# A change to a kernel

A Trainium2 kernel in raw Bass. Each change is traced through the code before it is run; then its result is given, and at the end why.

## The inputs

From the reference program:

~~~python
kernel_name = 'mk_metaformer_d1_conv_nchw256_r2_3c3033'
~~~

The reference program's inputs, by name, type and shape:

~~~text
x: float32 [1, 128, 40, 40]
L0_conv_w_qkv: float32 [384, 128]
L0_conv_b_qkv: float32 [384]
L0_conv_w_proj: float32 [128, 128]
L0_conv_b_proj: float32 [128]
L0_ffn_router_w: float32 [8, 128]
L0_ffn_w1: float32 [8, 128, 128]
L0_ffn_b1: float32 [8, 128]
L0_ffn_w2: float32 [8, 128, 128]
L0_ffn_b2: float32 [8, 128]
~~~

## The kernel

This version passes the check below. Parts that the changes do not touch are left out, as marked.

~~~python
from contextlib import ExitStack
import numpy as np
import concourse.bass as bass
from concourse import mybir
F32 = mybir.dt.float32
I32 = mybir.dt.int32
ALU = mybir.AluOpType
ACT = mybir.ActivationFunctionType
AX = mybir.AxisListType.X
C = 128
HEADS = 8
HC = C // HEADS
SZ = 40
L = SZ * SZ
K = 17
PAD = K // 2
K2 = K * K
PS = SZ + 2 * PAD
IMG = 3168
IMGP = PS + IMG
SLAB = (PS + 1) * K
NU = 9
# ... lines 23 to 25 left out
NZK, NZV = 4, 4
SKEW = 1079
BIG = 1e30
Q = 400
NQ = L // Q
NB = 3
NC3 = 3 * C + K
# ... lines 33 to 45 stand in the diff
TS = TW // HC
NPS = TS + 1
PW, PL = 34, 8
PN = PL + PW * SZ + 4
NR = 23
E8 = 8
TT = 100
NT = L // TT
# ... lines 54 to 58 left out
def consts():
    s, _, base = lanes()
    p = np.arange(C)
    r, hs = s % HC, s // HC
# ... lines 63 to 76 left out
    t["ident"] = p[:, None] == np.arange(2 * C)[None] % C
    l = base[:, None] + np.arange(4)[None]
# ... lines 79 to 88 stand in the diff
    t["row_of"] = np.arange(NR)[None] == (p // 8 + p % 8)[:, None]
    t["head_of"] = head[:, None] == p[None] // HC
# ... lines 91 to 94 left out
    off, at, parts = 0, {}, []
# ... lines 96 to 118 left out
def turns(x):
    olds = [x - 2, x - 1] if x >= 2 else [x - 1]
# ... lines 121 to 127 stand in the diff
        def sem(name):
            return ctx.enter_context(nc.semaphore(name))
        def dram(name, n):
            return nc.dram_tensor(name, [n], F32, kind="Internal")
        def v(t, off, *dims, parts=C, p0=0):
            pitch = t[:].ap[0][0]
            return bass.AP(t[:].tensor, t[:].offset + p0 * pitch + off, [[pitch, parts]] + [list(d) for d in dims])
        def dv(t, off, *dims):
            return bass.AP(t[:].tensor, off, [list(d) for d in dims])
        con = sb("con", CTAB.shape[1])
        def cv(name, *dims, off=0, parts=C):
# ... lines 139 to 150 stand in the diff
        skb = sb("skb", 2 * NU * C)
# ... lines 152 to 183 stand in the diff
        epst = sb("epst", 2)
        stat = sb("stat", 2 * NT)
        hb = [v((kimg, vimg)[e // 4], e % 4 * Q, (1, Q)) for e in range(E8)]
        hw = [v(scn, i * Q, (1, Q)) for i in range(2)]
        combt = sbd
# ... lines 189 to 207 stand in the diff
        S = {n: sem(n) for n in names}
        zstored = [sem(f"zstored{i}") for i in range(2)]
        zskewed = [sem(f"zskewed{i}") for i in range(2)]
# ... lines 211 to 219 stand in the diff
            if not ROT or K * y // C != K * ROT[-1][0] // C:
# ... lines 221 to 227 stand in the diff
            eng.dma_start(dv(zsl, zrow(b), (SLAB, C), (1, SLAB)), src[:]).then_inc(done, 16)
        def load_skewed(eng, b, dst, off, done):
            eng.dma_start(v(dst, off, (1, SKEW)),
                          dv(zsl, zrow(b) - FRONT, (SLAB + 1, C), (1, SKEW))).then_inc(done, 16)
        def images_out(eng, img, d, done):
            eng.dma_start(dv(d, 0, (IMGP, C), (1, IMGP)), img[:]).then_inc(done, 16)
            eng.dma_start(dv(d, C * IMGP, (IMGP, 2 * HC), (1, IMGP)), v(img, 0, (1, IMGP), parts=2 * HC)).then_inc(done, 16)
        def images_in(eng, d, before, own, done):
            n = 8 * NCC
            eng.dma_start(v(before, 0, (1, GIMG), parts=n),
                          dv(d, (2 * HC + 1) * IMGP + 17 * PS + K + 1 - HC, (IMGP + 1, NCC), (HC * IMGP, 8), (1, GIMG))
# ... lines 239 to 244 stand in the diff
            return v(slabs, 2 * Q * e + Q * j, (1, Q))
        def weight_last(e):
# ... lines 247 to 249 left out
        def bands(x):
            full, split = halves_of(x)
            todo = []
# ... lines 253 to 261 left out
        mm = nc.tensor.matmul
        NROUTE = 26
        @block.sync
        def _(sp):
# ... lines 266 to 268 left out
            sp.dma_start(wk[:], wk_t).then_inc(S["w_kv"], 16)
            sp.dma_start(wv[:], wv_t).then_inc(S["w_kv"], 16)
            sp.dma_start(bk2[:], bkv).then_inc(S["w_kv"], 16)
            sp.dma_start(bp[:], bproj).then_inc(S["w_late"], 16)
            sp.dma_start(wp[:], wp_t).then_inc(S["w_late"], 16)
            sp.dma_start(rw[:], rw_t).then_inc(S["w_late"], 16)
            sp.dma_start(b1s[:], b1_t).then_inc(S["w_late"], 16)
            sp.dma_start(b2s[0:E8, :], b2).then_inc(S["w_late"], 16)
# ... lines 277 to 284 stand in the diff
            def zk_load(n):
                sp.wait_ge(zstored[n & 1], 16 * (n // 2 + 1))
# ... lines 287 to 301 stand in the diff
            sp.wait_ge(S["zslab"], NZK)
            for i in range(2):
# ... lines 304 to 312 stand in the diff
                    sp.wait_ge(skewv[x & 1], 16 * ((x - NZV) // 2 + 1))
                store_slab(sp, NZK + x % NZV, uv[x & 1], stored[x & 1])
# ... lines 315 to 344 stand in the diff
                    sp.wait_ge(S["kt_turned"], 36)
                    sp.wait_ge(S["vim_out"], 32)
                    sp.wait_ge(S["zt_ready"], 3 * NZK)
                    images_in(sp, vimd, gv, gv_own, S["vim_in"])
            sp.wait_ge(S["gv_ready"], 1)
            sp.dma_start(v(w1s, 0, (C, E8), (1, C)), w1.rearrange("e d f -> d e f")).then_inc(S["w_late"], 16)
            sp.dma_start(v(w2s, 0, (C, E8), (1, C)), w2.rearrange("e d f -> d e f")).then_inc(S["w_late"], 16)
            sp.wait_ge(S["fd_ready"], SZ)
# ... lines 353 to 375 left out
        def _(pool):
            gp = nc.gpsimd
            gp.memset(pm[0][:], 0.0).then_inc(S["zero_buf"], 1)
            gp.memset(kimg[:], 0.0).then_inc(S["zero_img"], 1)
            gp.memset(vimg[:], 0.0).then_inc(S["zero_img"], 1)
            pool.wait_ge(S["x_in"], 16 * NQ)
            pool.dma_start(con[:], ctab).then_inc(S["consts"], 16)
            gp.memset(pm[1][:], 0.0).then_inc(S["zero_buf"], 1)
            for i in range(2):
                gp.memset(sk[i][:], 0.0).then_inc(S["zero_buf"], 1)
            for i in range(2):
                gp.memset(v(sv[i], SKEW, (1, NU * C - SKEW)), 0.0).then_inc(S["zero_buf"], 1)
# ... lines 388 to 393 stand in the diff
                for dst, d0, a, n, b in bands(x):
                    gp.tensor_tensor(v((wb, wsplit)[dst][x & 1], TW * (a - d0), (2 * TW, n), (8, 4), (1, 8)),
                                     cv("band", (8, n), (K, 4), (1, 8), off=BOFF - 7 + x + 4 * a - HB * b),
# ... lines 397 to 437 stand in the diff
                                     v(gv_own, 0, (1, GIMG), parts=8 * NCC), ALU.subtract).then_inc(S["gv_ready"], 1)
            for k in range(NQ):
                pool.wait_ge(S["y_evac"], k + 1)
                gp.tensor_tensor(xln[:, k * Q:(k + 1) * Q], xln[:, k * Q:(k + 1) * Q],
                                 tok[:, k * Q:(k + 1) * Q], ALU.add).then_inc(S["y_sum"], 1)
        def norm_scalar(act, n0, src, dst, eps):
# ... lines 444 to 447 left out
            act.wait_ge(S["var_ready"], n0 // NQ + 1)
            nc.scalar.activation(v(stat, 0, (1, NT), parts=TT), bank(0, (1, NT), parts=TT), ACT.Sqrt,
                                 bias=epst[0:TT, eps:eps + 1]).then_inc(S["std_ready"], 1)
        @block.scalar
        def _(act):
            act.dma_start(wq2[:, 0:C], wq_t).then_inc(S["w_q"], 16)
# ... lines 454 to 460 stand in the diff
            act.wait_ge(S["w_kv"], 48)
            def image(dst, b, ready, copied):
                act.wait_ge(S["zero_img"], b + 1)
                for k in range(NQ):
                    act.wait_ge(S[ready], k + 1)
                    nc.scalar.activation(v(dst, (PAD + 1 + 10 * k) * PS + PAD, (PS, 10), (1, SZ)),
                                         bank(k, (SZ, 10), (1, SZ)), ACT.Identity,
                                         bias=bk2[:, b:b + 1]).then_inc(S[copied], 1)
            def slab_of(img, x, dst):
                return nc.scalar.activation(v(dst, 0, (K, PS + 1), (1, K)), v(img, x, (PS, PS + 1), (1, K)), ACT.Copy)
            def zslab(n):
                act.wait_ge(S["k_copied"], NQ)
                if n >= 2:
                    act.wait_ge(zstored[n & 1], 16 * (n // 2))
                slab_of(kimg, K * ZORDER[n], uv[n & 1]).then_inc(S["zslab"], 1)
            def slab(x):
                if x < 2:
                    act.wait_ge(zstored[x & 1], 32)
                else:
                    act.wait_ge(stored[x & 1], 16 * (x // 2))
# ... lines 481 to 494 stand in the diff
                    w = (4, 4, 1)[g] * C
                    if ZORDER[n]:
                        dst = [v(zt, (ZORDER[n] - 1) * NU * C + 4 * g * C, (1, w))]
                    else:
                        dst = [v(kt[i], 4 * g * C, (1, w)) for i in range(2)]
# ... lines 500 to 528 stand in the diff
                for g in range(NB):
                    act.wait_ge(S["shifted"], NB * x + g + 1)
                    a = g * NC3
                    nc.scalar.activation(v(ex[x & 1], a, (1, NC3)), v(scn, (x & 1) * NB * NC3 + a, (1, NC3)), ACT.Exp,
                                         scale=-1.0, bias=lowest[:, NB * (x & 1) + g:NB * (x & 1) + g + 1],
                                         accum_out=den[:, NB * x + g:NB * x + g + 1]).then_inc(S["exps"], 1)
# ... lines 535 to 580 left out
        def _(pe):
            pe.wait_ge(S["const_set"], 4)
            norm_tensor(pe, 0, xt, lambda k: [(S["x_in"], 16 * NQ)])
            pe.wait_ge(S["w_kv"], 48)
            for k in range(NQ):
# ... lines 586 to 601 stand in the diff
                              xln[:, y * SZ:(y + 1) * SZ], start=True, stop=True, skip_group_check=True)
                last.then_inc(S["qy_ready"], 1)
            pe.wait_ge(S["qy_copied"], NQ)
            for k in range(NQ):
                pe.wait_ge(S["v_copied"], k + 1)
                for x in range(10 * k, 10 * k + 10):
                    last = mm(bank(k, (1, SZ), off=SZ * (x % 10)), cv("ident", (1, C), off=C - x), v(qy, x, (SZ, SZ)),
                              start=True, stop=True, skip_group_check=True)
                last.then_inc(S["qr_ready"], 1)
# ... lines 611 to 662 stand in the diff
                        pe.wait_ge(S["kh_zero"], 2)
                        pe.wait_ge(S["w_ready"], bands_until(x))
                        pe.wait_ge(S["inj_ready"], x + 1)
                    if x >= 1:
                        pe.wait_ge(S["shifted"], NB * (x - 1) + g + 1)
                    def score(i, n, w, first):
                        b = NTW * g + i + n
                        mm(bank(g, (1, NC3), parts=TW, p0=TW * i), w, v((kt, kh)[b & 1][x & 1], b // 2 * C, (1, NC3)),
                           start=first, stop=False, skip_group_check=True)
# ... lines 672 to 678 stand in the diff
                    for i in twice:
                        score(i, 2, v(wsplit[x & 1], (NTW * g + i - split[0]) * TW, (1, TW)), False)
# ... lines 681 to 683 left out
            def turn_probs(x):
                if x >= 1:
                    pe.wait_ge(S["masked"], x)
                for g in range(NB):
                    pe.wait_ge(S["exps"], NB * x + g + 1)
                    for lw in range(3):
                        nc.tensor.transpose(bank(3 + lw, (8, HC), (7, 8), off=C * g + 7),
                                            v(ex[x & 1], g * NC3 + lw * C, (1, C)), cv("ident", (1, C)))
                for g in range(NB):
# ... lines 693 to 698 stand in the diff
                pe.wait_ge(skewv[x & 1], 16 * (x // 2 + 1))
                if x >= 1:
                    pe.wait_ge(S["o_used"], x)
                parts = [(u, i, *touched_tile(u, i)) for u in range(NU) for i in range(NTW) if touched_tile(u, i)]
                for u, i, a, z in parts:
                    at0 = PL + PW * a + 8 * u + TS * i - 1 - a
                    final = not any(q[0] > u and q[1] == i for q in parts)
                    last = mm(bank(6, (1, NPS * (z - a)), off=NPS * a, parts=TW, p0=TW * i),
                              v(sv[x & 1], u * C + TW * i, (1, TW)),
# ... lines 708 to 716 stand in the diff
                if 0 <= i - 1 < SZ:
                    turn_probs(i - 1)
                if 0 <= i - 2 < SZ:
                    products(i - 2)
            pe.wait_ge(S["shifted"], NB * SZ)
            pe.wait_ge(S["masked"], SZ)
            pe.wait_ge(S["o_used"], SZ)
# ... lines 724 to 727 left out
            for cc in range(NCC):
                n = live(cc)
                for k in range(NQ):
                    pe.wait_ge(S["vprod"], NQ * cc + k + 1)
                    last = mm(bank(4 + k, (1, Q)), cv("sel", (1, C), off=HC - 1 - cc, parts=n),
                              v(pr[cc & 1], k * Q, (1, Q), parts=n), start=(cc == 0), stop=(cc == NCC - 1),
                              skip_group_check=True)
# ... lines 735 to 737 left out
            for k in range(NQ):
                first = True
                for g, (a, z, o) in enumerate(RROWS):
                    lo, hi = max(a, 10 * k), min(z, 10 * k + 10)
                    if lo < hi:
                        last = mm(bank(k, (1, SZ * (hi - lo)), off=SZ * (lo - 10 * k)), cv("head_of"),
                                  v(rexp, SZ * (o + lo - a), (1, SZ * (hi - lo))), start=first,
                                  stop=not any(max(b[0], 10 * k) < min(b[1], 10 * k + 10) for b in RROWS[g + 1:]),
                                  skip_group_check=True)
                        first = False
# ... lines 748 to 776 left out
            def down(k, e, at):
# ... lines 778 to 784 left out
                mm(bank(4, (1, Q)), v(w2s, e * C, (1, C)), hw[e & 1], start=False, stop=(e == E8 - 1),
                   skip_group_check=True).then_inc(S["y_done"], 1)
# ... lines 787 to 822 left out
            nc.vector.tensor_tensor(dst[:, c], cen[:, c], bank(4 + k, (1, Q)), ALU.mult).then_inc(S["normed"], 1)
# ... lines 824 to 833 left out
        def _(dve):
            tt = nc.vector.tensor_tensor
# ... lines 836 to 839 left out
            dve.wait_ge(S["x_in"], 16 * NQ)
            norm_vector(dve, 0, xt, tok, xln, NQ)
# ... lines 842 to 847 stand in the diff
                                               v(bqr, 10 * k, (1, 10), (0, SZ)), ALU.mult, ALU.add
                                               ).then_inc(S["qy_copied"], 1)
            dve.wait_ge(S["zero_buf"], 10)
            for k in range(NQ):
# ... lines 852 to 888 stand in the diff
                        halves[0] += 1
                        dve.wait_ge(S["kt_half"], halves[0])
# ... lines 891 to 894 left out
            def shift(x, g):
                dve.wait_ge(S["scores_done"], NB * x + g + 1)
                if x >= 2:
                    dve.wait_ge(S["exps"], NB * (x - 2) + g + 1)
                i = NB * (x & 1) + g
                nc.vector.tensor_tensor_reduce(v(scn, i * NC3, (1, NC3)), bank(g, (1, NC3)), cv("pos"), 1.0, 3e38,
                                               ALU.add, ALU.min, lowest[:, i:i + 1]).then_inc(S["shifted"], 1)
            def weigh(x):
                dve.wait_ge(S["pt_done"], x + 1)
# ... lines 904 to 936 stand in the diff
            turn(1)
# ... lines 938 to 944 stand in the diff
                        shift(i, g)
                if i + 2 < SZ:
# ... lines 947 to 952 stand in the diff
            for cc in range(NCC):
# ... lines 954 to 1046 left out
def kernel(x, L0_conv_w_qkv, L0_conv_b_qkv, L0_conv_w_proj, L0_conv_b_proj,
# ... lines 1048 to 1050 left out
    x, wqkv, bqkv = np.asarray(x), np.asarray(L0_conv_w_qkv), np.asarray(L0_conv_b_qkv)
    p = np.arange(C)
# ... lines 1053 to 1066 stand in the diff
        "w1": t(np.asarray(L0_ffn_w1)), "b1_t": t(np.asarray(L0_ffn_b1).T),
        "w2": t(np.asarray(L0_ffn_w2)), "b2": t(np.asarray(L0_ffn_b2)),
# ... lines 1069 to 1076 left out
~~~

## The check

Each version is built for the chip and then run in the instruction-level simulator with its race detector on. The run must end, and the outputs must be finite and agree with the reference within bounds. A version can fail by a data race, a semaphore race, a deadlock, NaN or inf, wrong values, a read of memory that it has not written, or a refusal by the build. The simulator fills memory that was never written with NaN and refuses most reads of bytes that still belong to an earlier tile. The race detector takes semaphore waits and drains, with what follows from them, as order. Queue order serves between TensorE's matmuls and transposes, except in the row-tile case below; on another engine it does not order a compute instruction's write after an earlier compute instruction's read, whatever the distance. It also counts as data races, when nothing orders them, two engines on one PSUM bank and 32-partition quadrant, reads included; two matmuls from different row tiles of one tiling mode into one bank and quadrant; and two Pool instructions in which different Q7 cores both read or both write the same 16 partitions, the cores being counted from each operand's start partition. A wait on an engine's compute instruction covers its earlier compute instructions. Most reads of SBUF or PSUM bytes last written under another tensor's name are refused, padding included.

## Change 1, to the kernel above

~~~diff
--- before.py
+++ after.py
@@ -33,13 +33,21 @@
 KTW = NU * C + K
 GW = 26
 YP = SZ + 2 * 8 - 1
+NCC = HC - 1
 KH = SZ + 8
 BOFF = 80
 BW = 208
 HB = C // 2
 TKW = 216
 NSPLIT = 4
-NCC = HC - 1
+KIMX = PS * (PS + 1)
+NX = SZ + NCC - 1
+GX = NX * (PS + 1)
+GX0 = 21
+XC = 4
+NXC = SZ // XC
+XE = XC * SZ
+GROUPS = ((0, 4), (4, 8), (8, 12), (12, 15))
 GIMG = (SZ - 1) * PS + SZ + NCC
 TW = 32
 NTW = C // TW
@@ -79,10 +87,13 @@
     dy, dx = l // K - PAD, l % K - PAD
     y = np.arange(SZ)
     inside = lambda d: (y[None, None] + d[:, :, None] >= 0) & (y[None, None] + d[:, :, None] < SZ)
-    t["rm"], t["cm"] = inside(dy), inside(dx)
-    hot = (hs[:, None] == np.arange(8)[None]) & (r[:, None] != 0)
-    t["hot"] = hot
-    t["hot_rev"] = hot[:, ::-1]
+    first, second = (hs % 2 == 1) & (r != 0), (hs % 2 == 0) & (r != 0)
+    rows = inside(dy)
+    t["rm"] = np.concatenate([rows, rows[:, :1] * first[:, None, None], rows[:, :1] * second[:, None, None]], 1)
+    t["cm"] = np.concatenate([inside(dx), inside(dx)[:, :1], inside(dx)[:, :1]], 1)
+    t["hot_of"] = (p % 8)[:, None] == np.arange(8)[None]
+    yy = np.arange(NR)[None] == (p // 8 + p % 8)[:, None]
+    t["edge_y"] = np.stack([yy & (p % 8 == a)[:, None] for a in range(8)], 1)
     j = np.arange(NPS)[None, None] + TS * (p[:, None, None] // TW)
     yy = y[None, :, None]
     t["slot_o"] = (p[:, None, None] >= HC * (j - 1) + yy % HC) & (p[:, None, None] < HC * j + yy % HC)
@@ -121,7 +132,7 @@
     if len(olds) == 2 and olds[0] // K == olds[1] // K:
         return [("turn2", olds[0] % K, olds[0] // K)]
     return [("turn1", o % K, o // K) for o in olds]
-def program(nc, x_in, wq_t, wqr_t, wk_t, wv_t, wp_t, bq_rot, bq_s, bkv, bproj, rw_t, w1, b1_t, w2, b2, ctab, out):
+def program(nc, x_in, wq_t, wqr_t, wk_t, wv_t, wp_t, bq_rot, bq_n, bkv, bproj, rw_t, w1, b1_t, w2, b2, ctab, out):
     with ExitStack() as ctx:
         def sb(name, cols, dt=F32):
             return ctx.enter_context(nc.sbuf_tensor(name, [C, cols], dt))
@@ -139,12 +150,15 @@
             o, n = CAT[name]
             return v(con, o + off, *(dims or [(1, n)]), parts=parts)
         kimg, vimg = sb("kimg", IMGP), sb("vimg", IMGP)
-        xt, xln = sb("xt", L), sb("xln", L)
+        xt, xln = sb("xt", L), sb("xln", NCC * XE)
         qrot, sbd, ebd = sb("qrot", SZ * YP), sb("sbd", SZ * YP), sb("ebd", L)
-        wide = sb("wide", 2 * L)
+        wide = sb("wide", L + NX * SZ)
         frot = wide[:, 0:L]
         tok = frot
         lg = wide[:, L:2 * L]
+        dkx = wide[:, L:L + NX * SZ]
+        qn = frot
+        qb = xln
         qy = ebd
         den, rt = sb("den", SZ * NB), sb("rt", SZ * NB)
         uv = [sb(f"uv{i}", SLAB) for i in range(2)]
@@ -152,32 +166,31 @@
         sk = [skb[:, i * NU * C:(i + 1) * NU * C] for i in range(2)]
         zt = sb("zt", 3 * NU * C)
         slabs = sb("slabs", 2 * NU * C + 2 * KTW + 4 * 8 * KH + 2 * 8 * KH)
-        sv = [slabs[:, i * NU * C:(i + 1) * NU * C] for i in range(2)]
-        a0 = 2 * NU * C
-        kt = [slabs[:, a0 + i * KTW:a0 + (i + 1) * KTW] for i in range(2)]
-        a0 += 2 * KTW
-        wb = [slabs[:, a0 + i * 8 * KH:a0 + (i + 1) * 8 * KH] for i in range(2)]
-        wsplit = [slabs[:, a0 + (i + 2) * 8 * KH:a0 + (i + 3) * 8 * KH] for i in range(2)]
-        a0 += 4 * 8 * KH
-        inj = [slabs[:, a0 + i * 8 * KH:a0 + (i + 1) * 8 * KH] for i in range(2)]
+        kt = [slabs[:, i * KTW:(i + 1) * KTW] for i in range(2)]
+        a0 = 2 * KTW
+        sv = [slabs[:, a0 + i * NU * C:a0 + (i + 1) * NU * C] for i in range(2)]
+        a0 += 2 * NU * C
+        inj, wsplit, wb = [[slabs[:, a0 + (2 * j + i) * 8 * KH:a0 + (2 * j + i + 1) * 8 * KH] for i in range(2)]
+                           for j in range(3)]
         scn, exb = sb("scn", 2 * NB * NC3), sb("exb", 2 * NB * NC3)
         ex = [exb[:, i * NB * NC3:(i + 1) * NB * NC3] for i in range(2)]
         lowest = sb("lowest", 2 * NB)
         pm = [sb(f"pm{i}", PN) for i in range(2)]
-        mx = [sb(f"mx{i}", 4 * SZ) for i in range(2)]
-        hotp = [sb(f"hotp{i}", 8 * SZ) for i in range(2)]
+        mx = [sb(f"mx{i}", 6 * SZ) for i in range(2)]
+        pb = sb("pb", 2 * SZ)
         osel = sb("osel", NPS * SZ)
         prb = sb("prb", 2 * L)
         pr = [prb[:, i * L:(i + 1) * L] for i in range(2)]
         kh = [prb[:, i * KTW:(i + 1) * KTW] for i in range(2)]
+        kx = prb[:, 0:KIMX]
+        kprod, kacc = sb("kprod", NCC * XE), sb("kacc", 2 * XE)
+        gk = [[v(scn, i * GX0 * (PS + 1), (1, GX0 * (PS + 1))) for i in range(2)],
+              [v(sv[0], i * (GX - GX0 * (PS + 1)), (1, GX - GX0 * (PS + 1))) for i in range(2)]]
         wq2, wqr, wk, wv, wp = sb("wq2", 2 * C), sb("wqr", C), sb("wk", C), sb("wv", C), sb("wp", C)
-        qspread = [sv, kt]
-        prod = [pr[0], pr[1], ebd, pr[1]]
-        gk, gk_own = wide, scn
         gv, gv_own = zt, skb
         qhalf = kimg
         rexp = zt
-        bqr, bqs, bk2, bp = sb("bqr", SZ), sb("bqs", HC), sb("bk2", 2), sb("bp", 1)
+        bqr, bqn, bk2, bp = sb("bqr", SZ), sb("bqn", 1), sb("bk2", 2), sb("bp", 1)
         rw, b1s, b2s = sb("rw", E8), sb("b1s", E8), sb("b2s", C)
         w1s, w2s = sk
         mean_w = sb("mean_w", C)
@@ -189,19 +202,19 @@
         ps = ctx.enter_context(nc.psum_tensor("ps", [C, 8 * 512], F32))
         def bank(b, *dims, off=0, parts=C, p0=0):
             return v(ps, 512 * b + off, *dims, parts=parts, p0=p0)
-        kimd, vimd = dram("kimd", (C + 2 * HC) * IMGP), dram("vimd", (C + 2 * HC) * IMGP)
+        kimd, vimd = dram("kimd", (C + 2 * HC + 1) * KIMX), dram("vimd", (C + 2 * HC) * IMGP)
+        qd = dram("qd", C * L)
         zsl = dram("zsl", (NZK + NZV) * ZBUF + GAP)
         frd = dram("frd", 2 * C * L)
         combd = dram("combd", E8 * L)
         names = """x_in w_q w_kv w_late consts const_set zero_img zero_buf gaps_in
             mean_ready centred sq_ready var_ready std_ready rstd_ready rstd_spread normed
-            k_ready v_ready k_copied v_copied qt_ready qt_copied q_spread
+            k_ready v_ready k_copied v_copied qn_ready qn_copied qn_out
             bq_scaled qy_ready qy_copied qr_ready qr_copied
-            kim_out kim_in vim_out vim_in gk_ready gv_ready
+            kx_zero kx_copied kx_out vim_out vim_in dk_ready gv_ready qb_zero kmul kadd_part kadd_sum kadd
             zslab zt_ready zt_copied
-            pq_ready kprod kpair kacc sb_copied
             qhalf_in slab_copied w_ready inj_ready kt_half kt_turned scores_done shifted exps pt_done mask_ready masked
-            kh_zero hot eb_red av_done o_used fd_ready
+            kh_zero pb_masked eb_red av_done o_used fd_ready
             eb_perm vprod vacc rot_out nat_in zsum rden rexp_ready r_nat att_nat proj_done
             resid logit_ready route comb_ready comb_t comb_copied
             h_ready comb_out c_ready gelu_done weighted y_done y_evac y_sum out_sent""".split()
@@ -211,9 +224,11 @@
         stored = [sem(f"stored{i}") for i in range(2)]
         skewv = [sem(f"skewv{i}") for i in range(2)]
         kh_in = [sem(f"kh_in{i}") for i in range(2)]
+        gk_in = [sem(f"gk_in{i}") for i in range(2)]
+        q_in = [sem(f"q_in{i}") for i in range(len(GROUPS))]
         weights_in = [sem(f"weights_in{k}") for k in range(1, NQ)]
         block = ctx.enter_context(nc.Block())
-        ZORDER = (1, 2, 3, 0)
+        ZORDER = (0, 1, 2, 3)
         RROWS = ((0, 16, 0), (9, 32, 16), (25, 40, 39))
         ROT = []
         for y in range(SZ):
@@ -221,7 +236,7 @@
                 ROT.append([y, y])
             ROT[-1][1] = y + 1
         def zt_bank(n, g):
-            return (4, 4, 0, 3)[n] + g if n < 3 else (3, 0, 1)[g]
+            return 4 + (3 * n + g) % 4
         def zrow(b):
             return b * ZBUF + GAP
         def store_slab(eng, b, src, done):
@@ -239,6 +254,12 @@
                           ).then_inc(done, 16)
             eng.dma_start(v(own, 0, (1, GIMG), parts=n),
                           dv(d, K + 1 - HC, (IMGP + 1, NCC), (HC * IMGP, 8), (1, GIMG))).then_inc(done, 16)
+        def edges_in(eng, part):
+            a, n = ((0, GX0), (GX0, NX - GX0))[part]
+            for dst, row in zip(gk[part], (2 * HC + 1, 0)):
+                eng.dma_start(v(dst, 0, (1, n * (PS + 1)), parts=8 * NCC),
+                              dv(kimd, row * KIMX + (K + 1 - HC + a) * (PS + 1), (KIMX + PS + 1, NCC), (HC * KIMX, 8),
+                                 (1, n * (PS + 1)))).then_inc(gk_in[part], 16)
         def live(cc):
             return 8 * (NCC - cc)
         def weight_slab(j, e):
@@ -277,8 +298,6 @@
             sp.wait_ge(S["zero_buf"], 1)
             n = NZK + NZV + 1
             sp.dma_start(dv(zsl, 0, (ZBUF, n), (1, GAP)), v(pm[0], 0, (1, GAP), parts=n)).then_inc(S["gaps_in"], 16)
-            sp.wait_ge(S["k_copied"], NQ)
-            images_out(sp, kimg, kimd, S["kim_out"])
             def zk_store(n):
                 sp.wait_ge(S["zslab"], n + 1)
                 store_slab(sp, ZORDER[n], uv[n & 1], zstored[n & 1])
@@ -287,15 +306,33 @@
                 if n >= 2:
                     sp.wait_ge(S["zt_ready"], 3 * (n - 1))
                 load_skewed(sp, ZORDER[n], sk[n & 1], K * ZORDER[n], zskewed[n & 1])
+            def q_load(c, g):
+                if c == 0:
+                    sp.wait_ge(S["qb_zero"], 1)
+                    sp.wait_ge(S["qn_out"], 16)
+                else:
+                    sp.wait_ge(S["kmul"], 4 * (c - 1) + g + 1)
+                for cc in range(*GROUPS[g]):
+                    n = NCC - cc
+                    sp.dma_start(v(qb, cc * XE, (1, XE), parts=8 * n),
+                                 dv(qd, cc * L + c * XE, (0, n), (HC * L, 8), (1, XE))).then_inc(q_in[g], 16)
+            zk_store(0)
+            sp.wait_ge(S["kx_copied"], 1)
+            sp.dma_start(dv(kimd, 0, (KIMX, C), (1, KIMX)), kx).then_inc(S["kx_out"], 16)
+            sp.dma_start(dv(kimd, C * KIMX, (KIMX, 2 * HC + 1), (1, KIMX)), v(kx, 0, (1, KIMX), parts=2 * HC + 1)
+                         ).then_inc(S["kx_out"], 16)
             sp.wait_ge(S["zero_buf"], 4)
             sp.wait_ge(S["gaps_in"], 16)
-            sp.wait_ge(S["kim_out"], 32)
-            sp.wait_ge(S["normed"], NQ)
-            images_in(sp, kimd, gk, gk_own, S["kim_in"])
-            zk_store(0)
+            zk_load(0)
+            sp.wait_ge(S["qn_copied"], NQ)
+            sp.dma_start(dv(qd, 0, (L, C), (1, L)), qn).then_inc(S["qn_out"], 16)
             zk_store(1)
-            zk_load(0)
+            sp.wait_ge(S["kx_out"], 32)
+            edges_in(sp, 0)
             zk_load(1)
+            edges_in(sp, 1)
+            for g in range(len(GROUPS)):
+                q_load(0, g)
             zk_store(2)
             zk_store(3)
             sp.wait_ge(S["qr_copied"], NQ)
@@ -304,9 +341,9 @@
                 sp.dma_start(v(qhalf, 0, (1, SZ * YP), parts=HB, p0=HB * i), v(qrot, 0, (1, SZ * YP), parts=HB, p0=HB * (1 - i))
                              ).then_inc(S["qhalf_in"], 16)
             zk_load(2)
+            for g in range(len(GROUPS)):
+                q_load(1, g)
             zk_load(3)
-            sp.wait_ge(S["v_copied"], NQ)
-            images_out(sp, vimg, vimd, S["vim_out"])
             def store(x):
                 sp.wait_ge(S["slab_copied"], x + 1)
                 if x >= NZV:
@@ -315,30 +352,37 @@
             def load(x):
                 sp.wait_ge(stored[x & 1], 16 * (x // 2 + 1))
                 if x < 2:
-                    sp.wait_ge(S["pq_ready"], NQ * NCC)
+                    sp.wait_ge(S["dk_ready"], 2)
                 else:
                     sp.wait_ge(S["av_done"], x - 1)
                 load_skewed(sp, NZK + x % NZV, sv[x & 1], 0, skewv[x & 1])
             def half_blocks(x):
                 if x == 0:
-                    sp.wait_ge(S["zt_copied"], 3 * NZK)
-                    sp.wait_ge(S["kacc"], HC // 2)
+                    sp.wait_ge(S["zt_copied"], 3)
+                    sp.wait_ge(S["kx_out"], 32)
                 else:
                     sp.wait_ge(S["kt_turned"], x)
                 a, b = kh[x & 1], kt[x & 1]
                 sp.dma_start(v(a, 0, (1, KTW), parts=HB), v(b, 0, (1, KTW), parts=HB, p0=HB)).then_inc(kh_in[x & 1], 16)
                 sp.dma_start(v(a, 0, (1, KTW - C), parts=HB, p0=HB), v(b, C, (1, KTW - C), parts=HB)
                              ).then_inc(kh_in[x & 1], 16)
+            half_blocks(0)
+            half_blocks(1)
             store(0)
             store(1)
             load(0)
             load(1)
-            half_blocks(0)
-            half_blocks(1)
+            sp.wait_ge(S["v_copied"], NQ)
+            images_out(sp, vimg, vimd, S["vim_out"])
             for i in range(SZ):
                 if i + 2 < SZ:
                     store(i + 2)
                     half_blocks(i + 2)
+                if i == 0:
+                    q_load(2, 0)
+                c, g = divmod(i + 9, XC)
+                if c < NXC:
+                    q_load(c, g)
                 if 2 <= i:
                     load(i)
                 if i == SZ - 3:
@@ -388,6 +432,10 @@
                 gp.memset(v(kt[i], NU * C, (1, K)), 0.0).then_inc(S["zero_buf"], 1)
             gp.memset(qrot[:], 0.0).then_inc(S["zero_buf"], 1)
             gp.memset(sbd[:], 0.0).then_inc(S["zero_buf"], 1)
+            pool.wait_ge(S["var_ready"], 1)
+            gp.memset(kx, 0.0).then_inc(S["kx_zero"], 1)
+            pool.wait_ge(S["qy_ready"], NQ)
+            gp.memset(qb[:], 0.0).then_inc(S["qb_zero"], 1)
             def spread(x):
                 if x >= 2:
                     pool.wait_ge(S["scores_done"], NB * (x - 1))
@@ -397,41 +445,45 @@
                                      v((qrot, qhalf)[(a + b) & 1], x * YP + 4 * a, (8, n), (1, 4), (1, 8)), ALU.mult
                                      ).then_inc(S["w_ready"], 1)
             def boundary(x):
-                gp.tensor_tensor(v(inj[x & 1], 0, (8, KH), (1, 8)), cv("hot_rev", (0, KH), (1, 8)),
+                pool.wait_ge(S["kadd"], x // XC + 1)
+                gp.tensor_tensor(v(inj[x & 1], 0, (8, KH), (1, 8)), cv("hot_of", (0, KH), (1, 8)),
                                  v(sbd, x * YP, (1, KH), (1, 8)), ALU.mult).then_inc(S["inj_ready"], 1)
             def mask(x):
                 if x >= 2:
                     pool.wait_ge(S["masked"], x - 1)
-                gp.tensor_tensor(v(mx[x & 1], 0, (SZ, 4), (1, SZ)), cv("rm", (SZ, 4), (1, SZ)),
-                                 cv("cm", (SZ, 4), (0, SZ), off=x), ALU.mult).then_inc(S["mask_ready"], 1)
-            def pick(x):
-                pool.wait_ge(S["masked"], x + 1)
-                if x >= 2:
-                    pool.wait_ge(S["eb_red"], x - 1)
-                gp.tensor_tensor(v(hotp[x & 1], 0, (8 * HC, 2), (8, HC), (1, 8)),
-                                 v(pm[x & 1], PL, (HC * PW + 1, 2), (PW, HC), (1, 8)),
-                                 cv("hot", (0, 2), (0, HC), (1, 8)), ALU.mult)
-                gp.tensor_tensor(v(hotp[x & 1], 16 * HC, (8, 8), (1, 8)),
-                                 v(pm[x & 1], PL + 2 * (HC * PW + 1), (PW, 8), (1, 8)),
-                                 cv("hot", (0, 8), (1, 8)), ALU.mult).then_inc(S["hot"], 1)
+                gp.tensor_tensor(v(mx[x & 1], 0, (SZ, 6), (1, SZ)), cv("rm", (SZ, 6), (1, SZ)),
+                                 cv("cm", (SZ, 6), (0, SZ), off=x), ALU.mult).then_inc(S["mask_ready"], 1)
+            def boundary_mul(c, g):
+                a, z = GROUPS[g]
+                pool.wait_ge(q_in[g], 16 * (z - a) * (c + 1))
+                if g < 3:
+                    pool.wait_ge(S["kadd_sum"], 4 * (c - 1) + max(g, 1))
+                else:
+                    pool.wait_ge(S["kadd"], c)
+                n = 8 * NCC
+                gp.tensor_tensor(v(kprod, a * XE, (XE, z - a), (1, XE), parts=n), v(qb, a * XE, (XE, z - a), (1, XE), parts=n),
+                                 v(dkx, (c * XC + a) * SZ, (SZ, z - a), (1, XE), parts=n), ALU.mult).then_inc(S["kmul"], 1)
             pool.wait_ge(S["consts"], 16)
             pool.wait_ge(S["qr_copied"], NQ)
+            mask(0)
+            mask(1)
             pool.wait_ge(S["qhalf_in"], 32)
             spread(0)
             spread(1)
-            mask(0)
-            mask(1)
-            pool.wait_ge(S["sb_copied"], NQ)
+            pool.wait_ge(S["dk_ready"], 2)
             boundary(0)
             boundary(1)
+            boundary_mul(1, 0)
+            boundary_mul(1, 1)
             for i in range(SZ + 2):
                 if 2 <= i + 1 < SZ:
                     spread(i + 1)
                     boundary(i + 1)
                 if 2 <= i < SZ:
                     mask(i)
-                if 0 <= i - 2 < SZ:
-                    pick(i - 2)
+                c, g = divmod(i + 6, XC)
+                if (c, g) > (1, 1) and c < NXC:
+                    boundary_mul(c, g)
                 if i == SZ - 1:
                     pool.wait_ge(S["vim_in"], 32)
                     gp.tensor_tensor(v(gv, 0, (1, GIMG), parts=8 * NCC), v(gv, 0, (1, GIMG), parts=8 * NCC),
@@ -454,7 +506,7 @@
             act.dma_start(wq2[:, C:2 * C], wq_t).then_inc(S["w_q"], 16)
             act.dma_start(wqr[:], wqr_t).then_inc(S["w_q"], 16)
             act.dma_start(bqr[:], bq_rot).then_inc(S["w_q"], 16)
-            act.dma_start(bqs[:], bq_s).then_inc(S["w_q"], 16)
+            act.dma_start(bqn[:], bq_n).then_inc(S["w_q"], 16)
             act.wait_ge(S["const_set"], 4)
             nc.scalar.activation(stat[0:1, 0:1], epst[0:1, 1:2], ACT.Sqrt)
             norm_scalar(act, 0, tok, pr[0], 0)
@@ -481,14 +533,11 @@
                 slab_of(vimg, x, uv[x & 1]).then_inc(S["slab_copied"], 1)
             image(kimg, 0, "k_ready", "k_copied")
             zslab(0)
-            for k in range(NQ):
-                act.wait_ge(S["qt_ready"], k + 1)
-                nc.scalar.activation(v(ex[k // 2], (k % 2) * 4 * C, (1, 4 * C), parts=TT),
-                                     bank(4 + k, (1, 4 * C), parts=TT), ACT.Copy).then_inc(S["qt_copied"], 1)
+            zslab(1)
             image(vimg, 1, "v_ready", "v_copied")
-            zslab(1)
             act.wait_ge(S["v_copied"], NQ)
-            act.wait_ge(S["qt_copied"], NQ)
+            zslab(2)
+            zslab(3)
             def zt_copy(n):
                 for g in range(3):
                     act.wait_ge(S["zt_ready"], 3 * n + g + 1)
@@ -500,29 +549,10 @@
                     for d in dst:
                         last = nc.scalar.activation(d, bank(zt_bank(n, g), (1, w)), ACT.Copy)
                     last.then_inc(S["zt_copied"], 1)
-            for cc in range(NCC):
-                if cc >= 2:
-                    act.wait_ge(S["pq_ready"], NQ * (cc - 1))
-                for i in range(2):
-                    nc.scalar.activation(v(qspread[cc & 1][i], 0, (C, 8), (8, HC), (1, 8), parts=TT),
-                                         v(ex[i], cc, (C, 8), (0, HC), (HC, 8), parts=TT), ACT.Copy
-                                         ).then_inc(S["q_spread"], 1)
-                if cc == 1:
-                    zt_copy(0)
-                if cc == 2:
-                    zt_copy(1)
-                if cc == 4:
-                    zslab(2)
-                    zslab(3)
-                if cc == 10:
-                    slab(0)
-                    slab(1)
-            for k in range(NQ):
-                act.wait_ge(S["kacc"], HC // 2)
-                nc.scalar.mul(v(sbd, 7 + 10 * k, (1, 10), (YP, SZ)), bank(4 + k, (SZ, 10), (1, SZ)), -HC ** -0.5
-                              ).then_inc(S["sb_copied"], 1)
-            zt_copy(2)
-            zt_copy(3)
+            for n in range(NZK):
+                zt_copy(n)
+            slab(0)
+            slab(1)
             def exps(x):
                 if x >= 2:
                     act.wait_ge(S["pt_done"], x - 1)
@@ -586,16 +616,13 @@
                 pe.wait_ge(S["normed"], k + 1)
                 mm(bank(k, (1, Q)), wk[:], xln[:, k * Q:(k + 1) * Q], start=True, stop=True).then_inc(S["k_ready"], 1)
             pe.wait_ge(S["w_q"], 80)
-            for t in range(NT):
-                last = mm(bank(4 + t // 4, (1, C), off=C * (t % 4), parts=TT), xln[:, t * TT:(t + 1) * TT], wqr[:],
-                          start=True, stop=True, skip_group_check=True)
-                if t % 4 == 3:
-                    last.then_inc(S["qt_ready"], 1)
+            for k in range(NQ):
+                mm(bank(4 + k, (1, Q)), wqr[:], xln[:, k * Q:(k + 1) * Q], start=True, stop=True).then_inc(S["qn_ready"], 1)
             for k in range(NQ):
                 pe.wait_ge(S["k_copied"], k + 1)
                 mm(bank(k, (1, Q)), wv[:], xln[:, k * Q:(k + 1) * Q], start=True, stop=True).then_inc(S["v_ready"], 1)
             for k in range(NQ):
-                pe.wait_ge(S["qt_copied"], k + 1)
+                pe.wait_ge(S["qn_copied"], k + 1)
                 for y in range(10 * k, 10 * k + 10):
                     rho = K * y % C
                     last = mm(bank(4 + k, (1, SZ), off=SZ * (y % 10)), wq2[:, C - rho:2 * C - rho],
@@ -611,52 +638,22 @@
             def zturn(n):
                 pe.wait_ge(zskewed[n & 1], 16 * (n // 2 + 1))
                 for g in range(3):
-                    if n == 0:
-                        pe.wait_ge(S["qy_copied"], NQ)
-                    elif n == 1:
-                        pe.wait_ge(S["zt_copied"], 3)
-                    elif n == 2:
-                        pe.wait_ge(S["kprod"], NQ * NCC)
-                    else:
-                        pe.wait_ge(S["zt_copied"], (6, 7, 8)[g])
+                    if 3 * n + g >= 4:
+                        pe.wait_ge(S["zt_copied"], 3 * n + g - 3)
                     for i in range((4, 4, 1)[g]):
                         last = nc.tensor.transpose(bank(zt_bank(n, g), (1, C), off=i * C),
                                                    v(sk[n & 1], (4 * g + i) * C, (1, C)), cv("ident", (1, C)))
                     last.then_inc(S["zt_ready"], 1)
-            for cc in range(NCC + 3):
-                for k in range(NQ):
-                    if cc < NCC:
-                        if cc == 0:
-                            pe.wait_ge(S["qr_copied"], k + 1)
-                        else:
-                            pe.wait_ge(S["kprod"], NQ * (cc - 1) + k + 1)
-                        pe.wait_ge(S["q_spread"], 2 * cc + k // 2 + 1)
-                        for i in range(4):
-                            t = 4 * k + i
-                            last = nc.tensor.transpose(bank(k, (1, TT), off=TT * i, parts=live(cc)),
-                                                       v(qspread[cc & 1][t // 8], (t % 8) * C, (1, live(cc)), parts=TT),
-                                                       cv("ident", (1, TT), parts=TT))
-                        last.then_inc(S["pq_ready"], 1)
-                if cc in (0, 1):
-                    zturn(cc)
-                if cc >= 2:
-                    pair = cc // 2 - 1
-                    pe.wait_ge(S["kpair"], pair + 1)
-                    if pair == 0:
-                        pe.wait_ge(S["zt_copied"], 6)
-                    n = live(2 * pair)
-                    for k in (0, 1) if cc % 2 == 0 else (2, 3):
-                        last = mm(bank(4 + k, (1, Q)), cv("unperm", (1, C), parts=n),
-                                  v(prod[2 * pair & 3], k * Q, (1, Q), parts=n),
-                                  start=(pair == 0), stop=(2 * pair == NCC - 1), skip_group_check=True)
-                    if cc & 1:
-                        last.then_inc(S["kacc"], 1)
+            pe.wait_ge(S["qy_copied"], NQ)
+            for n in range(NZK):
+                zturn(n)
             def scores(x):
                 full, split = halves_of(x)
                 for g in range(NB):
                     if g == 0:
                         if x == 0:
-                            pe.wait_ge(S["zt_copied"], 3 * NZK)
+                            pe.wait_ge(S["zt_copied"], 3)
+                            pe.wait_ge(S["qr_copied"], NQ)
                         else:
                             pe.wait_ge(S["kt_turned"], x)
                         pe.wait_ge(kh_in[x & 1], 32 * (x // 2 + 1))
@@ -672,7 +669,7 @@
                     def join(i):
                         t = NTW * g + i
                         return mm(bank(g, (1, C), parts=TW, p0=TW * i), v(inj[x & 1], t * TW, (1, TW)),
-                                  cv("ident", (1, C)), start=False, stop=True, skip_group_check=True)
+                                  cv("unperm", (1, C)), start=False, stop=True, skip_group_check=True)
                     for i in range(NTW):
                         score(i, full[NTW * g + i], v(wb[x & 1], (NTW * g + i) * TW, (1, TW)), True)
                     twice = [t - NTW * g for t in split if t // NTW == g]
@@ -693,6 +690,11 @@
                     last = mm(bank(7, (2, HC), (1, 2), off=2 * HC * g + 1, parts=K),
                               v(ex[x & 1], g * NC3 + 3 * C, (1, K)), cv("ident", (8, HC), (1, 2), off=6),
                               start=True, stop=True, skip_group_check=True)
+                for g in range(NB):
+                    for i in range(NTW):
+                        last = mm(bank(7, (64, 2), (1, NR), off=128 + HC * g + 1, parts=TW, p0=TW * i),
+                                  v(ex[x & 1], g * NC3 + TW * i, (1, TW)), cv("edge_y", (1, 2 * NR), off=2 * NR * i),
+                                  start=(g == 0), stop=(g == NB - 1), skip_group_check=True)
                 last.then_inc(S["pt_done"], 1)
             def products(x):
                 pe.wait_ge(S["masked"], x + 1)
@@ -708,9 +710,6 @@
                               v(pm[x & 1], at0, (PW - 1, z - a), (1, NPS)),
                               start=(u == 0), stop=final, skip_group_check=True)
                 last.then_inc(S["av_done"], 1)
-            pe.wait_ge(S["sb_copied"], NQ)
-            zturn(2)
-            zturn(3)
             for i in range(SZ + 2):
                 if i < SZ:
                     scores(i)
@@ -842,6 +841,15 @@
             dve.wait_ge(S["w_q"], 80)
             nc.vector.tensor_scalar(bqr[:], bqr[:], -HC ** -0.5, None, ALU.mult).then_inc(S["bq_scaled"], 1)
             dve.wait_ge(S["bq_scaled"], 1)
+            dve.wait_ge(S["normed"], NQ)
+            for k in range(NQ):
+                dve.wait_ge(S["qn_ready"], k + 1)
+                nc.vector.tensor_scalar(v(qn, 10 * k, (1, 10), (SZ, SZ)), bank(4 + k, (SZ, 10), (1, SZ)), bqn[:, 0:1],
+                                        -HC ** -0.5, ALU.add, ALU.mult).then_inc(S["qn_copied"], 1)
+            dve.wait_ge(S["k_copied"], NQ)
+            dve.wait_ge(S["kx_zero"], 1)
+            nc.vector.tensor_copy(v(kx, PAD * (PS + 1) + PAD + 1, (PS + 1, SZ), (1, SZ)),
+                                  v(kimg, (PAD + 1) * PS + PAD, (1, SZ), (PS, SZ))).then_inc(S["kx_copied"], 1)
             for k in range(NQ):
                 dve.wait_ge(S["qy_ready"], k + 1)
                 nc.vector.scalar_tensor_tensor(v(qy, k * Q, (SZ, 10), (1, SZ)), bank(4 + k, (SZ, 10), (1, SZ)), -HC ** -0.5,
@@ -852,37 +860,42 @@
                 dve.wait_ge(S["qr_ready"], k + 1)
                 nc.vector.tensor_copy(v(qrot, 10 * k * YP + 7, (YP, 10), (1, SZ)), bank(k, (SZ, 10), (1, SZ))
                                       ).then_inc(S["qr_copied"], 1)
-            dve.wait_ge(S["kim_in"], 32)
-            n = 8 * NCC
-            tt(v(gk, 0, (1, GIMG), parts=n), v(gk, 0, (1, GIMG), parts=n), v(gk_own, 0, (1, GIMG), parts=n), ALU.subtract
-               ).then_inc(S["gk_ready"], 1)
-            dve.wait_ge(S["gk_ready"], 1)
-            for cc in range(NCC):
-                n = live(cc)
-                if cc >= 4 and cc % 2 == 0:
-                    dve.wait_ge(S["kacc"], cc // 2 - 1)
-                if cc >= 3 and cc % 2:
-                    dve.wait_ge(S["kpair"], cc // 2)
-                for k in range(NQ):
-                    dve.wait_ge(S["pq_ready"], NQ * cc + k + 1)
-                    nc.vector.scalar_tensor_tensor(v(prod[cc & 3], k * Q, (SZ, 10), (1, SZ), parts=n),
-                                                   bank(k, (SZ, 10), (1, SZ), parts=n), bqs[0:n, cc:cc + 1],
-                                                   v(gk, cc + 10 * k * PS, (PS, 10), (1, SZ), parts=n),
-                                                   ALU.add, ALU.mult).then_inc(S["kprod"], 1)
-                if cc & 1:
-                    a, b = prod[cc & 2], prod[(cc & 2) + 1]
-                    dve.wait_ge(S["kprod"], NQ * (cc + 1))
-                    tt(v(a, 0, (1, L), parts=n), v(a, 0, (1, L), parts=n), v(b, 0, (1, L), parts=n), ALU.add
-                       ).then_inc(S["kpair"], 1)
-                elif cc == NCC - 1:
-                    dve.wait_ge(S["kprod"], NQ * NCC)
-                    nc.vector.memset(rt[:], 0.0).then_inc(S["kpair"], 1)
+            def edge_difference(part):
+                a, z = ((0, GX0), (GX0, NX))[part]
+                n = 8 * NCC
+                dve.wait_ge(gk_in[part], 32)
+                tt(v(dkx, a * SZ, (SZ, z - a), (1, SZ), parts=n),
+                   v(gk[part][0], K, (PS + 1, z - a), (1, SZ), parts=n),
+                   v(gk[part][1], 0, (PS + 1, z - a), (1, SZ), parts=n), ALU.subtract).then_inc(S["dk_ready"], 1)
+            def boundary_add(c, g):
+                dve.wait_ge(S["kmul"], 4 * c + g + 1)
+                a, z = GROUPS[g]
+                row = lambda r, n=2: v(kprod, r * XE, (1, n * XE), parts=8 * NCC)
+                acc = lambda n=2, o=0: v(kacc, o * XE, (1, n * XE), parts=8 * NCC)
+                if g < 3:
+                    tt(row(a), row(a), row(a + 2), ALU.add).then_inc(S["kadd_part"], 1)
+                    if g:
+                        dve.wait_ge(S["kadd_part"], 3 * c + g + 1)
+                        if g > 1:
+                            dve.wait_ge(S["kadd_sum"], 4 * c + g - 1)
+                        elif c:
+                            dve.wait_ge(S["kadd"], c)
+                        tt(acc(), row(0) if g == 1 else acc(), row(a), ALU.add).then_inc(S["kadd_sum"], 1)
+                else:
+                    dve.wait_ge(S["kadd_sum"], 4 * c + 2)
+                    tt(acc(), acc(), row(a), ALU.add).then_inc(S["kadd_sum"], 1)
+                    dve.wait_ge(S["kadd_sum"], 4 * c + 3)
+                    tt(acc(1), acc(1), acc(1, 1), ALU.add).then_inc(S["kadd_sum"], 1)
+                    dve.wait_ge(S["kadd_sum"], 4 * c + 4)
+                    n = 8 * NCC
+                    tt(v(sbd, XC * c * YP + 7, (YP, XC), (1, SZ), parts=n), v(kacc, 0, (SZ, XC), (1, SZ), parts=n),
+                       v(kprod, (NCC - 1) * XE, (SZ, XC), (1, SZ), parts=n), ALU.add).then_inc(S["kadd"], 1)
             halves = [0]
             def turn(x):
-                dve.wait_ge(S["zt_copied"], 3 * NZK)
+                todo = turns(x)
+                dve.wait_ge(S["zt_copied"], 3 * (todo[-1][2] + 2))
                 if x >= 2:
                     dve.wait_ge(S["scores_done"], NB * (x - 1))
-                todo = turns(x)
                 for n, (name, ph, a) in enumerate(todo):
                     if n:
                         last.then_inc(S["kt_half"], 1)
@@ -904,33 +917,43 @@
                 dve.wait_ge(S["mask_ready"], x + 1)
                 if x >= 2:
                     dve.wait_ge(S["av_done"], x - 1)
-                    dve.wait_ge(S["hot"], x - 1)
                 p_, m_ = pm[x & 1], mx[x & 1]
                 for a, n in ((0, HC), (1, HC), (2, 8)):
                     tt(v(p_, PL + a * (HC * PW + 1), (PW, n), (8, 3), (1, 8)),
                        bank(3, (8, n), (512, 3), (1, 8), off=56 + 8 * HC * a),
                        v(m_, HC * a, (1, n), (SZ, 3), (0, 8)), ALU.mult)
+                if x >= 1:
+                    dve.wait_ge(S["eb_red"], x)
+                tt(pb[:], bank(7, (64, 2), (1, SZ), off=128 + 8), v(m_, 4 * SZ, (1, 2 * SZ)), ALU.mult).then_inc(S["pb_masked"], 1)
                 tt(v(p_, PL + 24, (HC * PW + 1, 2), (PW, HC), (1, 2), parts=K),
                    bank(7, (2 * HC, 2), (2, HC), (1, 2), off=2, parts=K),
                    v(m_, 3 * SZ, (HC, 2), (1, HC), (0, 2), parts=K), ALU.mult)
                 tt(v(p_, PL + 24 + 2 * (HC * PW + 1), (PW, 8), (1, 2), parts=K),
                    bank(7, (2, 8), (1, 2), off=2 + 4 * HC, parts=K),
                    v(m_, 3 * SZ + 2 * HC, (1, 8), (0, 2), parts=K), ALU.mult).then_inc(S["masked"], 1)
+                dve.wait_ge(S["pb_masked"], x + 1)
+                tt(v(ebd, x, (SZ, SZ)), v(pb, 0, (1, SZ)), v(pb, SZ, (1, SZ)), ALU.add).then_inc(S["eb_red"], 1)
             def pick_out(x):
                 dve.wait_ge(S["av_done"], x + 1)
                 if x >= 1:
                     dve.wait_ge(S["fd_ready"], x)
                 tt(osel[:], bank(6, (1, NPS * SZ)), cv("slot_o"), ALU.mult).then_inc(S["o_used"], 1)
-            def boundary_probs(x):
-                dve.wait_ge(S["hot"], x + 1)
-                nc.vector.tensor_reduce(v(ebd, x, (SZ, SZ)), v(hotp[x & 1], 0, (8, SZ), (1, 8)), AX, ALU.add
-                                        ).then_inc(S["eb_red"], 1)
             def pick_sum(x):
                 dve.wait_ge(S["o_used"], x + 1)
                 nc.vector.tensor_reduce(v(frot, x, (SZ, SZ)), v(osel, 0, (NPS, SZ), (1, NPS)), AX, ALU.add
                                         ).then_inc(S["fd_ready"], 1)
             dve.wait_ge(S["consts"], 16)
-            dve.wait_ge(S["kacc"], HC // 2)
+            edge_difference(0)
+            dve.wait_ge(S["dk_ready"], 1)
+            for g, (a, z) in enumerate(GROUPS):
+                dve.wait_ge(q_in[g], 16 * (z - a))
+                n = 8 * NCC
+                tt(v(kprod, a * XE, (XE, z - a), (1, XE), parts=n), v(qb, a * XE, (XE, z - a), (1, XE), parts=n),
+                   v(dkx, a * SZ, (SZ, z - a), (1, XE), parts=n), ALU.mult).then_inc(S["kmul"], 1)
+            edge_difference(1)
+            for g in range(len(GROUPS)):
+                boundary_add(0, g)
+            dve.wait_ge(S["kx_out"], 32)
             for i in range(2):
                 nc.vector.memset(v(kh[i], KTW - C, (1, C), parts=HB, p0=HB), 0.0).then_inc(S["kh_zero"], 1)
             dve.wait_ge(S["kh_zero"], 2)
@@ -938,7 +961,6 @@
             for i in range(SZ + 3):
                 if 0 <= i - 3 < SZ:
                     pick_out(i - 3)
-                    boundary_probs(i - 3)
                     pick_sum(i - 3)
                 if i < SZ:
                     for g in range(NB):
@@ -947,6 +969,11 @@
                     turn(i + 2)
                 if 0 <= i - 1 < SZ:
                     weigh(i - 1)
+                if i == 0:
+                    boundary_add(1, 0)
+                c, g = divmod(i + 5, XC)
+                if c < NXC:
+                    boundary_add(c, g)
             dve.wait_ge(S["exps"], NB * SZ)
             nc.vector.reciprocal(rt[:], den[:]).then_inc(S["rden"], 1)
             dve.wait_ge(S["gv_ready"], 1)
@@ -1053,14 +1080,13 @@
     _, co, _ = lanes()
     rot = (p[:, None] - K * np.arange(SZ)[None]) % C
     rev = HC * (7 - p // HC) + p % HC
-    grp = HC * (7 - p % 8)[:, None] + np.arange(HC)[None]
     t = np.ascontiguousarray
     arrays = {
         "x_in": t(x.reshape(C, L)),
         "wq_t": t(wqkv[0:C].T), "wqr_t": t(wqkv[0:C][rev].T),
         "wk_t": t(wqkv[C:2 * C][co].T), "wv_t": t(wqkv[2 * C:3 * C][co].T),
         "wp_t": t(np.asarray(L0_conv_w_proj).T),
-        "bq_rot": t(bqkv[0:C][rot]), "bq_s": t(bqkv[0:C][grp]),
+        "bq_rot": t(bqkv[0:C][rot]), "bq_n": t(bqkv[0:C][rev].reshape(C, 1)),
         "bkv": t(np.stack([bqkv[C:2 * C][co], bqkv[2 * C:3 * C][co]], 1)),
         "bproj": t(np.asarray(L0_conv_b_proj).reshape(C, 1)),
         "rw_t": t(np.asarray(L0_ffn_router_w).T),
~~~

### Trace

1. Diff in order.
- Constants: KIMX=56·57=3192, NX=54, GX0=21, XE=160, GROUPS.
- Tables: rm and cm get 6 rows; hot_of and edge_y are new.
- Buffers: xln 2400, wide 3760, slabs reordered kt, sv, inj, wsplit, wb; new pb, kprod, kacc; kx in prb; gk[0] in scn, gk[1] over sv onward; qn=frot, qb=xln.
- DRAM: kimd with 161 rows, qd. Semaphores: gk_in, q_in, kmul, kadd_part, kadd_sum, kadd and others. zt banks 4..7.
- SP: edges_in, q_load, moved half_blocks. Pool: two memsets, boundary_mul; pick is gone.
- ACT: q spreading gone. PE: qn, zturn, unperm join, bank 7 edge matmuls. DVE: qn, kx, differences, boundary_add, weigh with pb. Host: bq_n.

2. kx and its image. Pool zeroes kx after `var_ready` 1, so the first norm's squares in pr[0] have been used (its hidden lines are not judged). DVE waits `k_copied` and `kx_zero`, copies, and SP stores after `kx_copied`. Rows 128..160 of kimd come from the second DMA. edges_in reads at most row 33+14+112=159, up to 2+14+54=70 columns of 57, spilling 14 columns into row 160, which is written. A live pair has j+cc<=14, so its last column is 2+14+39=55: inside. The spill meets q rows that were zeroed.

3. gk[1] extent. sv starts at 2·1169=2338. Two parts of 33·57=1881 end at 6100. inj is 4642..5410, wsplit 5410..6178, wb from 6178. So gk[1] covers sv, inj and wsplit. Could spread(0), issued before `dk_ready` 2, write wsplit under the DMA? A split tile needs a band past two 64-row halves: start x+4t plus about 66 reaches 128 at 62. At x=0,1 the start is at most 45. Only wb is written, at 6178 and above. halves_of is hidden. boundary(0) and load(0), load(1) do wait `dk_ready` 2.

4. The sv tails. Pool zeroes columns 1079..1151; gk[1] now overwrites them in 120 partitions, and load_skewed restores only 0..1078. Are zeros required? The last needed position for y=39 is 663+384+31=1078, so columns from 1079 meet only pm slots left at zero, or slots that slot_o removes. Finite image data times zero is zero. The memset comes before kx_zero on Pool, kx_copied and kx_out follow from it, so the DMA is ordered after it. It appears harmless, by inference about slots.

5. qb and q_load. Memset waits `qy_ready` 4, after every first-phase PE read of xln. q_load(0,g) waits `qb_zero` and `qn_out` 16. q_in[g] counts 16·(z-a) per c; the next c's load waits kmul 4(c-1)+g+1, so no later increment meets the earlier wait. kmul has two incrementers: DVE's four, then Pool. Pool's first waits `kadd_sum` 1, produced after DVE's four: ordered.

6. kprod and kacc. c=0: g=0 part 1; g=1 part 2, sum 1; g=2 waits sum 1, gives 2; g=3 waits 2, 3, 4 and gives kadd 1. kadd_sum is four per c. Pool mul(c,0) and (c,1) wait 4(c-1)+1, whose add is the last reader of rows 0..7; (c,2) waits 4(c-1)+2; (c,3) waits kadd c, covering row 14. kacc's overwrite at g=1 waits kadd c. dkx for c=0 reads to column 18, below 21; at c=9 it ends at (36+14)·40+160=2160, exactly the size.

7. Liveness. Pool i=3 needs kadd 2 for boundary(4): DVE runs (1,3) at i=2, after Pool mul (1,2) at i=0 and (1,3) at i=1. Generally boundary(4c) sits at Pool i=4c-1, add (c,3) at DVE i=4c-2, mul (c,3) at Pool i=4c-3, load (c,3) at SP i=4c-6. SP i=3 load (3,0) waits kmul 9, Pool mul (2,0) at i=2, which needs loads from SP i=0. Ends: SP at i=30, Pool 33, DVE 34. SP's half_blocks(1) before store(0) waits `kt_turned` 1; turn(1) needs zt_copied 6 and q_in of c=0, all issued earlier. No cycle appears.

8. Banks. zturn index 4 onward waits zt_copied index-3, the previous user of its bank; indices 0..3 follow qy_copied. turn_probs(0) writes banks 4 and 5 after `exps`, which ACT issues after all zt_copy. kh over kx: half_blocks(0) and kh_zero wait `kx_out` 32. scn is rewritten after `dk_ready` 1.

9. Bank 7 edges. g=0 starts per quadrant at columns 129..151 and 193..215; g=1 begins at 145, overlaps seven columns and adds, elsewhere the bit is clear and it overwrites. First_mm clears bits, leaving the K-row data, whose groups are closed. DVE reads 136..175, inside 129..183. `pt_done` rides on the last edge matmul; PE's next write waits `masked`, issued after the pb read. Heads: plane 0 takes a=2i, lane group 7-2i, odd: `first`. Plane 1 is even: `second`. Consistent with the old reversed transpose.

10. weigh and inj. pb is rewritten after `eb_red` x; the sum waits `pb_masked`. mx is reused after `masked`. hot_of selects p%8 in the 8j+h order, and unperm then moves it to lanes, replacing hot_rev after unperm. Partitions 120..127 of sbd are memset zero. The scale moved to qn: (q+b)·-HC^-0.5, same sign. ZORDER 0 first fills kt, so scores(0) needs zt_copied 3 only; turn(x) waits 3(a+2).

11. Space. Printed buffers sum to roughly 50,370 words; con is partly hidden, near 2,650. The limit of 208 KiB is 53,248 words. It seems to fit, though within a few KiB and with hidden entries.

12. Weighing. No printed line leads to a failure. The riskiest access is the gk[1] overlay; `pool.wait_ge(S["dk_ready"], 2)` and the SP wait in load close it, with the wb placement covering spread. Residual risks are SBUF space and the hidden halves_of. The forecast is a pass.

Verdict before the run: it passes the check (chance of passing: 79 in 100).

### Result

The version passed the check. It also gave the right result on a Trainium2 chip.

## Why change 1 passed

A near version read memory that it had not written, or went out of bounds:

~~~text
RuntimeError: Attempt to read data for sbuf tensor wide (id: 14) accessed memory that's partially uninitialized
~~~

From that version to this one (the hunks that bear on the fault; 3 others are left out):

~~~diff
--- before.py
+++ after.py
@@ -455,8 +457,11 @@
                 a, z = GROUPS[g]
                 pool.wait_ge(q_in[g], 16 * (z - a) * (c + 1))
-                if c >= 2:
-                    pool.wait_ge(S["kadd_part"], 4 * (c - 1) + g + 1)
-                gp.tensor_tensor(v(kprod, a * XE, (XE, z - a), (1, XE)), v(qb, a * XE, (XE, z - a), (1, XE)),
-                                 v(dkx, (c * XC + a) * SZ, (SZ, z - a), (1, XE)), ALU.mult).then_inc(S["kmul"], 1)
+                if g < 3:
+                    pool.wait_ge(S["kadd_sum"], 4 * (c - 1) + max(g, 1))
+                else:
+                    pool.wait_ge(S["kadd"], c)
+                n = 8 * NCC
+                gp.tensor_tensor(v(kprod, a * XE, (XE, z - a), (1, XE), parts=n), v(qb, a * XE, (XE, z - a), (1, XE), parts=n),
+                                 v(dkx, (c * XC + a) * SZ, (SZ, z - a), (1, XE), parts=n), ALU.mult).then_inc(S["kmul"], 1)
             pool.wait_ge(S["consts"], 16)
             pool.wait_ge(S["qr_copied"], NQ)
@@ -866,18 +871,24 @@
                 dve.wait_ge(S["kmul"], 4 * c + g + 1)
                 a, z = GROUPS[g]
-                row = lambda r, n=2: v(kprod, r * XE, (1, n * XE))
+                row = lambda r, n=2: v(kprod, r * XE, (1, n * XE), parts=8 * NCC)
+                acc = lambda n=2, o=0: v(kacc, o * XE, (1, n * XE), parts=8 * NCC)
                 if g < 3:
                     tt(row(a), row(a), row(a + 2), ALU.add).then_inc(S["kadd_part"], 1)
                     if g:
-                        dve.wait_ge(S["kadd_part"], 4 * c + g + 1)
-                        tt(row(0), row(0), row(a), ALU.add).then_inc(S["kadd_sum"], 1)
+                        dve.wait_ge(S["kadd_part"], 3 * c + g + 1)
+                        if g > 1:
+                            dve.wait_ge(S["kadd_sum"], 4 * c + g - 1)
+                        elif c:
+                            dve.wait_ge(S["kadd"], c)
+                        tt(acc(), row(0) if g == 1 else acc(), row(a), ALU.add).then_inc(S["kadd_sum"], 1)
                 else:
                     dve.wait_ge(S["kadd_sum"], 4 * c + 2)
-                    tt(row(0), row(0), row(a), ALU.add).then_inc(S["kadd_sum"], 1)
+                    tt(acc(), acc(), row(a), ALU.add).then_inc(S["kadd_sum"], 1)
                     dve.wait_ge(S["kadd_sum"], 4 * c + 3)
-                    tt(row(0, 1), row(0, 1), row(1, 1), ALU.add).then_inc(S["kadd_sum"], 1)
+                    tt(acc(1), acc(1), acc(1, 1), ALU.add).then_inc(S["kadd_sum"], 1)
                     dve.wait_ge(S["kadd_sum"], 4 * c + 4)
-                    tt(v(sbd, XC * c * YP + 7, (YP, XC), (1, SZ)), v(kprod, 0, (SZ, XC), (1, SZ)),
-                       v(kprod, (NCC - 1) * XE, (SZ, XC), (1, SZ)), ALU.add).then_inc(S["kadd"], 1)
+                    n = 8 * NCC
+                    tt(v(sbd, XC * c * YP + 7, (YP, XC), (1, SZ), parts=n), v(kacc, 0, (SZ, XC), (1, SZ), parts=n),
+                       v(kprod, (NCC - 1) * XE, (SZ, XC), (1, SZ), parts=n), ALU.add).then_inc(S["kadd"], 1)
             halves = [0]
             def turn(x):
@@ -937,6 +948,7 @@
             for g, (a, z) in enumerate(GROUPS):
                 dve.wait_ge(q_in[g], 16 * (z - a))
-                tt(v(kprod, a * XE, (XE, z - a), (1, XE)), v(qb, a * XE, (XE, z - a), (1, XE)),
-                   v(dkx, a * SZ, (SZ, z - a), (1, XE)), ALU.mult).then_inc(S["kmul"], 1)
+                n = 8 * NCC
+                tt(v(kprod, a * XE, (XE, z - a), (1, XE), parts=n), v(qb, a * XE, (XE, z - a), (1, XE), parts=n),
+                   v(dkx, a * SZ, (SZ, z - a), (1, XE), parts=n), ALU.mult).then_inc(S["kmul"], 1)
             edge_difference(1)
             for g in range(len(GROUPS)):
~~~

The change places `dkx` in the second part of `wide`. `edge_difference` writes it with `n = 8 * NCC`, which is 120 partitions, and no printed line writes partitions 120 to 127 of those columns before the products. The easiest break is therefore a product over all 128 partitions. `qb` is zeroed in full, but a zero factor does not make the other operand's bytes written.

The line that keeps it right is the DVE multiply for trip 0, `v(dkx, a * SZ, (SZ, z - a), (1, XE), parts=n), ALU.mult`, and its Pool twin in `boundary_mul`. The near version has both without `parts=n`. Its message names `wide` as partially uninitialized, which fits 120 written partitions out of 128. The first reader is likely the DVE multiply of group 0; the message does not name the instruction. The rule comes from the check and the message.

The near version also waited `kadd_part` for `4 * c + g + 1`, though each trip gives at most three increments. At c=1, g=1 that asks for 6 when fewer exist, so it would likely hang if it got that far (not run). This version waits `3 * c + g + 1`, and gives `kadd_sum` and `kacc` their own ordered waits.

The trace in hindsight. The forecast was right. Steps 5 to 7 carried it: the counts of `kmul`, `kadd_sum` and `kadd` recount correctly, as does the end of `dkx` at 2160. The trace missed the near version's risk: step 6 bounded `dkx` by columns only, and step 10 looked at partitions 120 to 127 for `sbd`, not for `wide`.

Step 3 leaned on the hidden `halves_of`, step 4 on an inference about slots, and step 11 on the hidden size of `con` (the printed buffers do add up to about 50,370 words). The pass settles the space doubt and shows no fault from the stale `sv` tails; the chip run also gave the right result.

To carry over. When a scratch operand is moved into part of a larger tensor and written on fewer than 128 partitions, compare the partition count of every reader with that of its writer, even where the other factor is zero. Recount a semaphore's increments per trip against the multiplier in its waits.
